# A change to a kernel

A Trainium2 kernel in Tile for eight cores. Each change is traced through the code before it is run; then its result is given, and at the end why.

## The inputs

From the reference program:

~~~python
kernel_name = 'mk_xattn_ffn_d1_seqx_r4_ccf8cf'
~~~

The reference program's inputs, by name, type and shape, before any split over the cores:

~~~text
x: bfloat16 [4, 512, 512]
ctx_1024: bfloat16 [4, 512, 256]
L0_xattn_in_proj_w: bfloat16 [512, 256]
L0_xattn_conv_w: bfloat16 [512, 4]
L0_xattn_conv_b: bfloat16 [512]
L0_xattn_x_proj_w: bfloat16 [48, 512]
L0_xattn_dt_proj_w: bfloat16 [512, 16]
L0_xattn_dt_proj_b: bfloat16 [512]
L0_xattn_A_log: bfloat16 [512, 16]
L0_xattn_D: bfloat16 [512]
L0_ffn_w_gate: bfloat16 [2048, 512]
L0_ffn_w_up: bfloat16 [2048, 512]
L0_ffn_w_down: bfloat16 [512, 2048]
~~~

## The kernel

This version passes the check below.

~~~python
import concourse.bass as bass
from concourse import mybir
F32 = mybir.dt.float32
BF = mybir.dt.bfloat16
AF = mybir.ActivationFunctionType
ALU = mybir.AluOpType
PSUM = bass.MemoryType.PSUM
P = 128
L = 512
NS = 16
CH = 128
NCH = L // CH
SEG = CH + 2
HN = 8
CHUNKS = [(0, 128), (128, 128), (256, 128), (384, 64), (448, 64)]
NK = len(CHUNKS)
LAST = NK - 1
LAT = 180
TICK = 3413.3
T0 = 8408
FILL_FROM = 36000
PATIENCE = 0
GATE_OFF = -10
SAME = 100
START = {"ACT": 18120, "DVE": 17600, "POOL": 12000, "PE": 15300, "SP": 15000, "DMA": 23840}
W_PRIO = [5, 15, 25]
BC_AT = {2: -20, 3: -20}
EXP_OFF = -25
HC_ENG = {(15, 0): "DVE", (15, 1): "DVE"}
BM_POOL = {1: -12, 4: -12, 8: -12}
GT_ENG = {2: "DVE", 3: "DVE", 4: "DVE"}
FPRIO = [60, 100, 130, 145, 160]
RS_BOOST = 20
class Task:
    def __init__(self, eng, dur, fn, deps, prio, lat, dma, ring, tmin, nolat, seq):
        self.eng, self.dur, self.fn, self.deps, self.prio = eng, dur, fn, deps, prio
        self.lat, self.dma, self.ring, self.tmin, self.nolat, self.seq = lat, dma, ring, tmin, nolat, seq
        self.start = self.done = None
class Ring:
    def __init__(self, n):
        self.n, self.order, self.readers = n, [], {}
    def release(self, task, readers):
        self.readers[task] = readers
    def ready(self):
        if len(self.order) < self.n:
            return 0
        readers = self.readers[self.order[-self.n]]
        if any(r.start is None for r in readers):
            return None
        return max(r.done for r in readers)
class Sched:
    def __init__(self, filler=None):
        self.left, self.n, self.filler, self.cols = [], 0, filler, {}
    def pe_time(self, at, cols, count=True):
        while cols > 0:
            k = int((at + T0) // TICK)
            busy = self.cols.get(k - 1, 0) >= 3060
            rate = 1 / 0.833 if not busy else 1.95 if self.cols.get(k - 2, 0) >= 3060 else 2.4
            room = (k + 1) * TICK - T0 - at
            n = min(cols, max(room * rate, 1))
            if count:
                self.cols[k] = self.cols.get(k, 0) + n
            at += n / rate
            cols -= n
        return int(at) + 1
    def fill(self, at):
        if self.filler is None or at < FILL_FROM:
            return
        while at - self.free["PE"] > 350:
            self.filler()
            self.free["PE"] = self.pe_time(self.free["PE"], 128)
    def ring(self, n):
        return Ring(n)
    def add(self, eng, dur, fn, deps, prio, lat=None, dma=None, ring=None, tmin=0, nolat=()):
        self.n += 1
        t = Task(eng, dur, fn, list(deps), prio, LAT if lat is None else lat, dma, ring, tmin, list(nolat), self.n)
        self.left.append(t)
        return t
    def ready(self, t):
        r = t.tmin
        for d in t.deps:
            if d.start is None:
                return None
            r = max(r, d.done + (0 if d in t.nolat else SAME if d.eng == t.eng and not d.dma else d.lat))
        if t.ring is not None:
            k = t.ring.ready()
            if k is None:
                return None
            r = max(r, k)
        return r
    def run(self):
        free = self.free = dict(START)
        log = []
        while self.left:
            first, cand = {}, []
            for t in self.left:
                r = self.ready(t)
                if r is not None:
                    at = max(r, free[t.eng])
                    cand.append((at, t))
                    first[t.eng] = min(first.get(t.eng, at), at)
            pick = {}
            for at, t in cand:
                if at <= first[t.eng] + PATIENCE:
                    key = (t.prio, at, t.seq)
                    if t.eng not in pick or key < pick[t.eng][0]:
                        pick[t.eng] = (key, at, t)
            _, t = min((at, t.seq) for _, at, t in pick.values())
            at, t = next((at, x) for _, at, x in pick.values() if x.seq == t)
            t.start = at
            if t.eng == "PE":
                self.fill(at)
                t.dur = self.pe_time(at, t.dur / 0.833) - at
            free[t.eng] = at + t.dur
            t.done = at + t.dur
            if t.dma:
                free["DMA"] = max(free["DMA"], t.done) + t.dma
                t.done = free["DMA"]
            if t.ring is not None:
                t.ring.order.append(t)
            self.left.remove(t)
            log.append(t)
            t.fn()
        self.log = log
        return max(t.done for t in log)
EPS = 1e-5
GROUPS = [list(range(8))]
def input_shard_spec():
    bat = ("core_a", "core_b")
    all8 = ("core_a", "core_b", "hbm")
    return {
        "x": (bat, None, None),
        "ctx_1024": (bat, None, None),
        "L0_xattn_dt_proj_w": ("hbm", None),
        "L0_xattn_dt_proj_b": ("hbm",),
        "L0_xattn_A_log": ("hbm", None),
        "L0_xattn_D": ("hbm",),
        "L0_ffn_w_gate": (all8, None),
        "L0_ffn_w_up": (all8, None),
        "L0_ffn_w_down": (None, all8),
    }
def kernel(tc, ins, outs):
    nc = tc.nc
    V, S, G, T, SP = nc.vector, nc.scalar, nc.gpsimd, nc.tensor, nc.sync
    out = outs[0]
    from contextlib import ExitStack
    with ExitStack() as es:
        sb = es.enter_context(tc.tile_pool(name="sb", bufs=1))
        w1 = es.enter_context(tc.tile_pool(name="w1", bufs=2))
        pp = es.enter_context(tc.tile_pool(name="pp", bufs=2, space=PSUM))
        py = es.enter_context(tc.tile_pool(name="py", bufs=2, space=PSUM))
        pf = es.enter_context(tc.tile_pool(name="pf", bufs=1, space=PSUM))
        es.enter_context(tc.manual_schedule())
        pr_es = ExitStack()
        pr = pr_es.enter_context(tc.tile_pool(name="pr", bufs=1))
        def t(shape, dt, name):
            return sb.tile(shape, dt, name=name)
        def tp(shape, dt, name):
            return pr.tile(shape, dt, name=name)
        def flat(x):
            return x[:].rearrange("p a b -> p (a b)")
        wgT = t([P, 8, 4 * 256], BF, "wgT")
        wuT = t([P, 8, 4 * 256], BF, "wuT")
        wdT = t([P, 8, 2 * 512], BF, "wdT")
        wgs = t([P, 4, 256], BF, "wgs")
        wus = t([P, 4, 256], BF, "wus")
        wds = t([P, 2, 512], BF, "wds")
        xsend = [t([P, 8, ln // 4], BF, f"xsend{c}") for c, (_, ln) in enumerate(CHUNKS)]
        xrecv = [t([P, 8, ln // 4], BF, f"xrecv{c}") for c, (_, ln) in enumerate(CHUNKS)]
        oshape = [[P, 256]] * 3 + [[64, 256], [32, 512]]
        osend = [t(sh, BF, f"osend{c}") for c, sh in enumerate(oshape)]
        orecv = [t([sh[0], 8, sh[1]], BF, f"orecv{c}") for c, sh in enumerate(oshape)]
        shared = [wgT[:], wuT[:], wdT[:]] + [a[:] for a in xrecv] + [a[:] for a in orecv]
        ctx_sb = tp([P, 4, 256], BF, "ctx_sb")
        W_sb = tp([P, 4, 256], BF, "W_sb")
        cw_sb = tp([P, 4, 4], BF, "cw_sb")
        cb_sb = tp([P, 4], BF, "cb_sb")
        xp_sb = tp([P, 512], BF, "xp_sb")
        dtw_sb = tp([P, 2, P], BF, "dtw_sb")
        al_sb = tp([P, 2, NS], BF, "al_sb")
        dtb_sb = tp([P, 2], BF, "dtb_sb")
        D_sb = t([P, 2], BF, "D_sb")
        xz = tp([P, 2, L], BF, "xz")
        xc = t([P, 4, 256], BF, "xc")
        wg_sb = tp([P, 2, 512], BF, "wg_sb")
        wu_sb = t([P, 2, 512], BF, "wu_sb")
        wd_sb = t([P, 4, 256], BF, "wd_sb")
        ctx_src = ins["ctx_1024"][0].rearrange("(lb p) d -> p lb d", p=P)
        ones = t([P, P], BF, "ones")
        onesd = t([P, P], BF, "onesd")
        ident = t([P, P], BF, "ident")
        V.memset(ones[:], 1.0)
        G.affine_select(
            out=ident[:], in_=ones[:], compare_op=ALU.is_equal, fill=0.0, base=0,
            pattern=[[-1, P]], channel_multiplier=1,
        )
        G.memset(xp_sb[:], 0.0)
        G.memset(dtw_sb[:], 0.0)
        S.preload_act_table_set("exp_and_others")
        SP.dma_start(out=W_sb[:], in_=ins["L0_xattn_in_proj_w"][:, :].rearrange("(et p) d -> p et d", p=P))
        SP.dma_start(out=cw_sb[:], in_=ins["L0_xattn_conv_w"][:, :].rearrange("(et p) k -> p et k", p=P))
        SP.dma_start(out=ctx_sb[:], in_=ctx_src)
        SP.dma_start(out=al_sb[:], in_=ins["L0_xattn_A_log"][:, :].rearrange("(et p) n -> p et n", p=P))
        SP.dma_start(out=wg_sb[:], in_=ins["L0_ffn_w_gate"][:, :].rearrange("(hb p) d -> p hb d", p=P))
        SP.dma_start(out=xp_sb[0:48, :], in_=ins["L0_xattn_x_proj_w"][:, :])
        SP.dma_start(out=cb_sb[:], in_=ins["L0_xattn_conv_b"][:].rearrange("(et p) -> p et", p=P))
        SP.dma_start(out=dtw_sb[:, :, 0:16], in_=ins["L0_xattn_dt_proj_w"][:, :].rearrange("(et p) r -> p et r", p=P))
        SP.dma_start(out=dtb_sb[:], in_=ins["L0_xattn_dt_proj_b"][:].rearrange("(et p) -> p et", p=P))
        hs = SP.snap(SP.partition_id() % 2)
        SP.dma_start(
            out=xz[:], in_=ins["x"][0][bass.ds(hs * 256, 256), :].rearrange("(et p) l -> p et l", p=P)
        )
        hv = V.snap(V.partition_id() % 2)
        SP.dma_start(out=wu_sb[:], in_=ins["L0_ffn_w_up"][:, :].rearrange("(hb p) d -> p hb d", p=P))
        SP.dma_start(out=wd_sb[:], in_=ins["L0_ffn_w_down"][:, :].rearrange("(db p) h -> p db h", p=P))
        SP.dma_start(out=D_sb[:], in_=ins["L0_xattn_D"][:].rearrange("(et p) -> p et", p=P))
        SP.dma_start(
            out=xc[:], in_=ins["x"][0][:, bass.ds(hs * 256, 256)].rearrange("(lb p) e -> p lb e", p=P)
        )
        nsem = 3 + 2 * NK
        cc = es.enter_context(tc.collective(replica_groups=GROUPS, shared_outs=shared, sems=nsem))
        sems = list(cc.sems)
        def bcast(dst, src, sem, **kw):
            inc = cc.remote_dma_broadcast_einops(dst, src, remote_sem=sem, **kw)
            cc.wait_inc(sem, inc, acquire=[dst])
        V.memset(onesd[:], 1.0 / 512.0)
        epst = t([P, 1], F32, "epst")
        V.memset(epst[:], EPS)
        nonesd = t([P, P], BF, "nonesd")
        V.memset(nonesd[:], -1.0 / 512.0)
        xin = tp([P, 4, 3 + L], BF, "xin")
        V.memset(xin[:, :, 0:3], 0.0)
        NAB = 4
        abuf = [t([P, HN, SEG], F32, f"abuf{i}") for i in range(NAB)]
        bbuf = [t([P, HN, SEG], BF, f"bbuf{i}") for i in range(NAB)]
        for i in range(NAB):
            G.memset(abuf[i][:, :, 0:2], 0.0)
            G.memset(bbuf[i][:, :, 0:2], 0.0)
        def late_memsets():
            for i in range(2):
                G.memset(aL[i][:, :, :, 0:2], 0.0)
                for j in range(2):
                    G.memset(bL[i][j][:, :, 0:2], 0.0)
        aL = [t([P, 2, NS, 66], F32, f"aL{i}") for i in range(2)]
        bL = [[t([P, NS, 66], BF, f"bL{i}{j}") for j in range(2)] for i in range(2)]
        mhalf = t([P, 2], F32, "mhalf")
        G.memset(mhalf[:], -0.5)
        nb = [0]
        slots = [(pp, "pro"), (pp, "pro"), (py, "y"), (py, "y"), (pf, "g"), (pf, "g"), (pf, "u"), (pf, "o")]
        def bank(shape, dt):
            pool, tag = slots[nb[0] % 8]
            nb[0] += 1
            return pool.tile(shape, dt, name="bk_" + tag, tag=tag, bufs=2 if tag == "g" else None)
        def transposes(blocks, ncols=1024):
            ps = bank([P, ncols], BF)
            for i, blk in enumerate(blocks):
                T.transpose(ps[:, i * P:(i + 1) * P], blk, ident[:])
            return ps
        ctxT = tp([P, 2, L], BF, "ctxT")
        WT = tp([P, 2, 512], BF, "WT")
        diagw = tp([P, 4, 4, P], BF, "diagw")
        xpT = tp([P, 4, P], BF, "xpT")
        dtT = tp([P, 256], BF, "dtT")
        u = tp([P, 4, L], BF, "u")
        xdbl = t([P, L], BF, "xdbl")
        delta = t([P, 2, L], F32, "delta")
        du = t([P, 2, L], BF, "du")
        uown = t([P, 2, L], BF, "uown")
        Bbc = t([P, 3, NS, CH], BF, "Bbc")
        Cbc = t([P, 3, NS, CH], BF, "Cbc")
        bc_dram = nc.dram_tensor("bc_dram", [NCH, 32, CH], BF)
        HL = 256
        wps = bank([P, P], F32)
        for i in range(26):
            T.matmul(wps[:], ones[:], ones[:], start=True, stop=True)
        for e2 in range(2):
            ps = transposes([W_sb[:, et, db * P:(db + 1) * P] for db in range(2) for et in (2 * e2, 2 * e2 + 1)], 512)
            dst, src = WT[:, :, e2 * 256:e2 * 256 + 256], ps[:].rearrange("p (a b) -> p a b", a=2)
            if e2 == 0:
                S.copy(dst, src)
            else:
                V.tensor_copy(dst, src)
        for lh in range(2):
            ps = transposes([ctx_sb[:, lb, db * P:(db + 1) * P] for db in range(2) for lb in range(2 * lh, 2 * lh + 2)], 512)
            dst, src = ctxT[:, :, lh * 256:lh * 256 + 256], ps[:].rearrange("p (a b) -> p a b", a=2)
            if lh == 1:
                S.copy(dst, src)
            else:
                V.tensor_copy(dst, src)
        def taps(eng, et):
            for k in range(4):
                eng.tensor_scalar(diagw[:, et, k, :], ident[:], cw_sb[:, et, k:k + 1], None, ALU.mult)
        taps(V, 0)
        taps(V, 1)
        taps(G, 3)
        aexp = t([P, 2, NS], F32, "aexp")
        Aneg = t([P, 2, NS], F32, "Aneg")
        S.activation(aexp[:], al_sb[:], AF.Exp)
        G.tensor_scalar(Aneg[:], aexp[:], -1.0, None, ALU.mult)
        def inproj(l0):
            for e2 in range(2):
                ps = bank([P, 2, HL], F32)
                for e in range(2):
                    et = 2 * e2 + e
                    for db in range(2):
                        T.matmul(ps[:, e, :], WT[:, db, et * P:(et + 1) * P], ctxT[:, db, l0:l0 + HL], start=db == 0, stop=db == 1)
                dst = xin[:, 2 * e2:2 * e2 + 2, 3 + l0:3 + l0 + HL]
                if e2 == 0:
                    S.copy(dst, ps[:])
                else:
                    V.tensor_copy(dst, ps[:])
        cb_f = t([P, 4], F32, "cb_f")
        def conv(l0, e2):
            ps = bank([P, 2, HL], F32)
            for e in range(2):
                et = 2 * e2 + e
                for k in range(4):
                    T.matmul(ps[:, e, :], diagw[:, et, k, :], xin[:, et, l0 + k:l0 + k + HL], start=k == 0, stop=k == 3)
            for e in range(2):
                et = 2 * e2 + e
                S.activation(u[:, et, l0:l0 + HL], ps[:, e, :], AF.Silu, bias=cb_f[:, et:et + 1])
        inproj(0)
        taps(V, 2)
        inproj(256)
        S.preload_act_table_set("silu_and_others")
        V.tensor_copy(cb_f[:], cb_sb[:])
        ps = transposes([wg_sb[:, hb, db * P:(db + 1) * P] for db in range(4) for hb in range(2)])
        V.tensor_copy(flat(wgs), ps[:])
        bcast(wgT[:], flat(wgs), sems[0], repeat="R p f -> S p R f")
        st = t([P, 2, 6], F32, "st")
        mv = t([P, 2, 2], F32, "mv")
        for et in range(2):
            V.bn_stats(st[:, et, :], xz[:, et, :])
        for et in range(2):
            V.bn_aggr(mv[:, et, :], st[:, et, :])
        ve = t([P, 2], F32, "ve")
        rstd = t([P, 2], F32, "rstd")
        V.tensor_scalar(ve[:], mv[:, :, 1], EPS, None, ALU.add)
        G.tensor_tensor(rstd[:], ve[:], mhalf[:, 0:2], ALU.pow)
        ps = transposes([xp_sb[:, et * P:(et + 1) * P] for et in range(4)], 512)
        V.tensor_copy(flat(xpT), ps[:])
        ps = transposes([dtw_sb[:, et, :] for et in range(2)], 256)
        V.tensor_copy(dtT[:], ps[:])
        zt = xz
        sz = t([P, 2, L], BF, "sz")
        dtb_f = t([P, 2], F32, "dtb_f")
        V.tensor_copy(dtb_f[:], dtb_sb[:])
        conv(0, 0)
        conv(0, 1)
        conv(256, 0)
        def xproj(l0):
            ps = bank([P, HL], F32)
            for et in range(4):
                T.matmul(ps[:], xpT[:, et, :], u[:, et, l0:l0 + HL], start=et == 0, stop=et == 3)
            V.tensor_copy(xdbl[:, l0:l0 + HL], ps[:])
        def bounce(src, c0):
            SP.dma_start(
                out=bc_dram[c0:c0 + 2, :, :].rearrange("c n l -> n c l"), in_=src.rearrange("n (c l) -> n c l", c=2),
            )
        def dtproj(l0):
            ps = bank([P, 2, HL], F32)
            for et in range(2):
                T.matmul(ps[:, et, :], dtT[:, et * P:(et + 1) * P], xdbl[:, l0:l0 + HL], start=True, stop=True)
            return ps
        def softplus(ps, l0):
            for et in range(2):
                S.activation(delta[:, et, l0:l0 + HL], ps[:, et, :], AF.Softplus, bias=dtb_f[:, et:et + 1])
        def own(l0):
            V.tensor_copy(uown[:, :, l0:l0 + HL], u[:, bass.ds(hv * 2, 2), l0:l0 + HL])
        def mkdu(l0):
            V.tensor_tensor(du[:, :, l0:l0 + HL], delta[:, :, l0:l0 + HL], uown[:, :, l0:l0 + HL], ALU.mult)
        def load_bc(c, which):
            if which == 0:
                SP.dma_start(out=Bbc[:, c % 3, :, :], in_=bc_dram[c, 0:16, :].partition_broadcast(P))
            else:
                SP.dma_start(out=Cbc[:, c % 3, :, :], in_=bc_dram[c, 16:32, :].partition_broadcast(P))
        for et in range(2):
            V.tensor_scalar(zt[:, et, :], xz[:, et, :], mv[:, et, 0:1], rstd[:, et:et + 1], ALU.subtract, ALU.mult)
        xproj(0)
        bounce(xdbl[16:48, 0:256], 0)
        load_bc(0, 0)
        load_bc(0, 1)
        load_bc(1, 0)
        load_bc(1, 1)
        S.activation(flat(sz), flat(zt), AF.Silu)
        conv(256, 1)
        S.preload_act_table_set("softplus")
        pe0 = dtproj(0)
        xproj(256)
        pe1 = dtproj(256)
        softplus(pe0, 0)
        softplus(pe1, 256)
        S.preload_act_table_set("exp_and_others")
        own(0)
        own(256)
        mkdu(0)
        slots_ = [(c, et, hf * HN, HN) for c in range(NCH - 1) for et in range(2) for hf in range(2)]
        slots_ += [(c, et, 0, NS) for c in (NK - 2, NK - 1) for et in range(2)]
        def abv(g):
            c, et, n0, nn = slots_[g]
            if nn == HN:
                return abuf[g % NAB][:], bbuf[g % NAB][:]
            return aL[et][:, c - (NK - 2), :, :], bL[et][c - (NK - 2)][:]
        def exps(j, lo=0, hi=HN):
            c, et, hf = j // 4, (j % 4) // 2, j % 2
            for n in range(lo, hi):
                nn = hf * HN + n
                src = delta[:, et, c * CH:(c + 1) * CH]
                if c < NCH - 1:
                    dst = abuf[j % NAB][:, n, 2:]
                else:
                    dst, src = aL[et][:, :, nn, 2:], src.rearrange("p (a b) -> p a b", a=2)
                S.activation(dst, src, AF.Exp, scale=Aneg[:, et, nn:nn + 1])
        def bcv(buf, g):
            c, et, n0, nn = slots_[g]
            l0, ln = CHUNKS[c]
            return buf[:, (l0 // CH) % 3, n0:n0 + nn, l0 % CH:l0 % CH + ln]
        def bmul(g, eng, half=None):
            c, et, n0, nn = slots_[g]
            l0, ln = CHUNKS[c]
            lo, hi = (0, nn) if half is None else (half * nn // 2, (half + 1) * nn // 2)
            eng.tensor_tensor(
                abv(g)[1][:, lo:hi, 2:], du[:, et, l0:l0 + ln].unsqueeze(1).to_broadcast([P, hi - lo, ln]), bcv(Bbc, g)[:, lo:hi, :], ALU.mult,
            )
        mkdu(256)
        xT = t([P, 2, L], BF, "xT")
        xd2 = t([P, 2, CH], BF, "xd2")
        diagD = t([P, 2, P], BF, "diagD")
        wgv = wgT[:].rearrange("p r (d h) -> p r d h", d=4)
        wuv = wuT[:].rearrange("p r (d h) -> p r d h", d=4)
        wdv = wdT[:].rearrange("p r (h d) -> p r h d", h=2)
        def mk_diagD():
            for et in range(2):
                V.tensor_scalar(diagD[:, et, :], ident[:], D_sb[:, et:et + 1], None, ALU.mult)
        pr_es.close()
        wk = es.enter_context(tc.tile_pool(name="wk", bufs=2, reuse_waits="tile"))
        def centred(c):
            r = xrecv[c]
            tk = CHUNKS[c][1] // 8
            def rt(i):
                return r[:].rearrange("p (b i) t -> p b i t", i=2).rearrange("p b h (e t) -> p b (h e) t", e=2)[:, :, i, :]
            xcp = pp.tile([P, 4, 4, tk], F32, name="xcp", tag="pro")
            T.matmul(xcp[:], ident[:], flat(r), start=True, stop=False)
            for j in range(4):
                T.matmul(xcp[:], nonesd[:], rt(j).unsqueeze(2).to_broadcast([P, 4, 4, tk]), start=False, stop=j == 3)
            return xcp
        def flat3(x):
            return x[:].rearrange("p a b c -> p (a b c)")
        def squares(xcp, tk):
            sq = wk.tile([P, 4, 4 * tk], BF, name="sq", tag="sq")
            S.activation(sq[:].rearrange("p d (b t) -> p b d t", b=4), xcp[:], AF.Square)
            xcn = wk.tile([P, 4, 4, tk], BF, name="xcn", tag="xcn")
            S.copy(flat3(xcn), flat3(xcp))
            return sq, xcn
        def scaled(xcn, rb, tk):
            xn = wk.tile([P, 4, 4, tk], BF, name="xn", tag="xn")
            V.tensor_tensor(xn[:], xcn[:], rb.rearrange("p (b t) -> p b t", b=4).unsqueeze(2).to_broadcast([P, 4, 4, tk]), ALU.mult)
            return xn
        def proj(ps, wv, xn, blocks):
            for i, H in enumerate(blocks):
                for d in range(4):
                    T.matmul(ps[:, i, :], wv[:, H // 2, d, (H % 2) * P:(H % 2 + 1) * P], xn[:, :, d, :], start=d == 0, stop=d == 3)
        def down(o, gt, tok, blocks, last):
            for i, H in enumerate(blocks):
                for d in range(4):
                    T.matmul(
                        o[:, :, d, :], wdv[:, H // 2, H % 2, d * P:(d + 1) * P], gt[:, i * tok:(i + 1) * tok],
                        start=False, stop=last and d == 3 and i == len(blocks) - 1,
                    )
        def residual(o, c):
            T.matmul(o[:], ident[:], flat(xrecv[c]), start=True, stop=False)
        def gather(c):
            bcast(orecv[c][:], osend[c][:], sems[3 + NK + c], repeat="R p f -> S p R f")
        def store(c, engs):
            l0, ln = CHUNKS[c]
            tk = ln // 8
            nq = 512 // oshape[c][1]
            i = 0
            for k in range(nq):
                for b in range(4):
                    engs[i % len(engs)].dma_start(
                        out=out[b, l0:l0 + ln, :].rearrange("(R t) (k d) -> t R k d", t=tk, k=nq)[:, :, k, :],
                        in_=orecv[c][k * 4 * tk + b * tk:k * 4 * tk + b * tk + tk, :, :],
                    )
                    i += 1
        ybank = py.tile([P, 4, CH], F32, name="ybank", tag="y")
        fbank = py.tile([P, 512], F32, name="fbank", tag="y")
        sch = Sched(lambda: T.matmul(fbank[:, 0:P], ones[:], ident[:], start=True, stop=True))
        add = sch.add
        hcs, ys, hh, st_ = {}, {}, {}, {}
        ring_h, ring_hc, ring_y, ring_pp = sch.ring(3), sch.ring(3), sch.ring(4), sch.ring(2)
        ring_g, ring_u, ring_o = sch.ring(2), sch.ring(1), sch.ring(1)
        rings_wk = {}
        def wring(tag, n=2):
            return rings_wk.setdefault(tag, sch.ring(n))
        NB = len(slots_)
        def pe_transposes(key, blocks):
            def fn():
                st_[key] = transposes(blocks)
            return fn
        t_wu0 = add("PE", 870, pe_transposes("wu", [wu_sb[:, hb, db * P:(db + 1) * P] for db in range(4) for hb in range(2)]), [], -30)
        t_wd0 = add("PE", 870, pe_transposes("wd", [wd_sb[:, db, hb * P:(hb + 1) * P] for hb in range(2) for db in range(4)]), [], -29)
        t_xt0 = add("PE", 870, pe_transposes("xT", [xc[:, lb, et * P:(et + 1) * P] for et in range(2) for lb in range(4)]), [], -28)
        t_wu1 = add("ACT", 947, lambda: S.copy(flat(wus), st_["wu"][:]), [t_wu0], W_PRIO[0])
        t_wd1 = add("ACT", 947, lambda: S.copy(flat(wds), st_["wd"][:]), [t_wd0], W_PRIO[1])
        t_xT = add("ACT", 947, lambda: S.copy(flat(xT), st_["xT"][:]), [t_xt0], W_PRIO[2])
        t_wu2 = add("POOL", 60, lambda: bcast(wuT[:], flat(wus), sems[1], repeat="R p f -> S p R f"), [t_wu1], -20, dma=5825, lat=1400)
        t_dD = add("DVE", 326, mk_diagD, [], 2)
        t_lm = add("POOL", 300, late_memsets, [], -60)
        t_exp, t_bm, t_scan, t_hc, t_carry, t_acc, t_gate = {}, {}, {}, {}, {}, {}, {}
        t_bc = {0: ([], []), 1: ([], [])}
        prio = lambda g, d=0: 10 * g + d
        def mk_wd2():
            return add("POOL", 60, lambda: bcast(wdT[:], flat(wds), sems[2], repeat="R p f -> S p R f"), [t_wd1, t_a2a[0]], -20, dma=5825, lat=1400)
        def mk_late(c):
            free = [] if c == 2 else [t_wd2]
            a = add("POOL", 230, lambda: G.tensor_copy(xd2[:, c % 2, :], xdbl[:, c * CH:(c + 1) * CH]), free, prio(BC_AT[c]), tmin=0)
            b = add("SP", 360, lambda: SP.dma_start(out=bc_dram[c, :, :], in_=xd2[16:48, c % 2, :]), [a], prio(BC_AT[c]), dma=91, lat=1900)
            return b
        def mk_late2(c, b, bdeps, cdeps):
            tb = add("SP", 360, lambda: load_bc(c, 0), [b] + bdeps, prio(BC_AT[c], 1), dma=1589, lat=1000)
            tc_ = add("SP", 360, lambda: load_bc(c, 1), [b] + cdeps, prio(BC_AT[c], 2), dma=1589, lat=1000)
            t_bc[c] = ([tb], [tc_])
        def do_scan(g):
            c, et, n0, nn = slots_[g]
            ln = CHUNKS[c][1]
            a, b = abv(g)
            h = hh[g] = wk.tile([P, nn, ln + 2], BF, name="h", tag="h", bufs=3)
            V.tensor_tensor_scan(
                h[:].rearrange("p n s -> p (n s)"), a.rearrange("p n s -> p (n s)"),
                b.rearrange("p n s -> p (n s)"), 0.0, ALU.mult, ALU.add,
            )
        def do_hc(g, part, eng):
            c, et, n0, nn = slots_[g]
            if part == 0:
                hcs[g] = wk.tile([P, nn, CHUNKS[c][1]], BF, name="hc", tag="hc", bufs=3)
            lo, hi = part * nn // 2, (part + 1) * nn // 2
            eng.tensor_tensor(hcs[g][:, lo:hi, :], hh[g][:, lo:hi, 2:], bcv(Cbc, g)[:, lo:hi, :], ALU.mult)
        def do_carry(g):
            c, et, n0, nn = slots_[g]
            ln = CHUNKS[c][1]
            h = hh[g]
            if g < 8:
                G.tensor_copy(bbuf[g % NAB][:, :, 1], h[:, :, ln + 1])
            elif g < 12:
                G.tensor_copy(bL[et][0][:, n0:n0 + nn, 1], h[:, :, ln + 1])
            else:
                G.tensor_copy(bL[et][1][:, :, 1], h[:, :, ln + 1])
        def do_acc(g, part):
            c, et, n0, nn = slots_[g]
            l0, ln = CHUNKS[c]
            if n0 == 0 and part == 0:
                ys[c, et] = ybank[:, (2 * c + et) % 4, 0:ln]
                T.matmul(ys[c, et], diagD[:, et, :], uown[:, et, l0:l0 + ln], start=True, stop=False)
            lo, hi = part * nn // 2, (part + 1) * nn // 2
            for n in range(lo, hi):
                T.matmul(ys[c, et], ident[:], hcs[g][:, n, :], start=False, stop=n0 + n == NS - 1)
        def do_gate1(c, et):
            l0, ln = CHUNKS[c]
            gt = st_["gt", c, et] = wk.tile([P, ln], BF, name="gt", tag="gt")
            V.tensor_tensor(gt[:], ys[c, et], sz[:, et, l0:l0 + ln], ALU.mult)
        def do_gate2(c, et):
            l0, ln = CHUNKS[c]
            V.tensor_tensor(
                xsend[c][:].rearrange("p s (e t) -> p s e t", e=2)[:, :, et, :],
                st_["gt", c, et][:].rearrange("p (s t) -> p s t", s=8),
                xT[:, et, l0:l0 + ln].rearrange("p (s t) -> p s t", s=8), ALU.add,
            )
        lsrc = {}
        t_a2a = {}
        for g in range(NB):
            c, et, n0, nn = slots_[g]
            l0, ln = CHUNKS[c]
            ch = l0 // CH
            if g == 4:
                t_wd2 = mk_wd2()
            if g in (8, 12):
                b = mk_late(ch)
                old = [x for x in range(4)] if ch == 3 else []
                mk_late2(ch, b, [y for x in old for y in t_bm[x]], [y for x in old for y in t_hc[x]])
            js = [g] if g < 12 else {12: [12, 13], 13: [14, 15]}.get(g, [])
            for j in js:
                dep = [t_scan[j - 4]] if 4 <= j < 12 else [t_lm] if j >= 12 else []
                t_exp[j] = [
                    add("ACT", 586, lambda j=j, k=k: exps(j, 2 * k, 2 * k + 2), dep, prio(g, EXP_OFF)) for k in range(4)
                ]
            if g < 12:
                ed = t_exp[g]
            else:
                ed = t_exp[12 + 2 * et] + t_exp[13 + 2 * et]
            bd = ([t_scan[g - 4]] if 4 <= g < 12 else [t_lm] if g >= 12 else []) + t_bc[ch][0]
            tb0 = 20060 if g < 4 else 23250 if g < 8 else 0
            if g in BM_POOL:
                b1 = add("POOL", 1107, lambda g=g: bmul(g, G, 0), bd, prio(g, BM_POOL[g]), tmin=tb0)
                t_bm[g] = [b1, add("POOL", 1107, lambda g=g: bmul(g, G, 1), bd + [b1], prio(g, BM_POOL[g]), tmin=tb0, nolat=[b1])]
            else:
                t_bm[g] = [add("DVE", 602, lambda g=g: bmul(g, V), bd, prio(g, -12), tmin=tb0)]
            if g < 4:
                cr = []
            elif g < 12:
                cr = [t_carry[g - 4]]
            elif g < 14:
                cr = [t_carry[8 + 2 * et], t_carry[9 + 2 * et]]
            else:
                cr = [t_carry[g - 2]]
            t_scan[g] = add("DVE", 2216 if nn == HN else 2249, lambda g=g: do_scan(g), ed + t_bm[g] + cr, prio(g), ring=ring_h)
            t_hc[g] = []
            for part in range(2):
                e = HC_ENG.get((g, part), "POOL")
                t_hc[g].append(add(
                    e, 1107 if e == "POOL" else 335, lambda g=g, part=part, e=e: do_hc(g, part, G if e == "POOL" else V),
                    [t_scan[g]] + t_bc[ch][1] + ([t_hc[g][0]] if part else []), prio(g, 3), ring=ring_hc if part == 0 else None,
                    tmin=22000 if g < 4 else 24900 if g < 8 else 0, nolat=[t_hc[g][0]] if part else [],
                ))
            rel = list(t_hc[g])
            if g < 14:
                t_carry[g] = add("POOL", 137, lambda g=g: do_carry(g), [t_scan[g]] + ([t_lm] if g >= 8 else []), prio(g, 1))
                rel.append(t_carry[g])
            ring_h.release(t_scan[g], rel)
            first = n0 == 0
            for part in range(2):
                d = [t_hc[g][part]] + ([t_dD] + t_acc.get(g - 1, []) if first and part == 0 else [t_acc[g][0]] if part else t_acc[g - 1])
                t_acc.setdefault(g, []).append(add(
                    "PE", int(.833 * ln * (nn // 2 + (first and part == 0))), lambda g=g, part=part: do_acc(g, part), d, prio(g, -200),
                    ring=ring_y if first and part == 0 else None,
                ))
                if first and part == 0:
                    ystart = t_acc[g][0]
            ring_hc.release(t_hc[g][0], t_acc[g])
            if n0 + nn == NS:
                g2 = add("DVE", 270 + int(1.74 * ln), lambda c=c, et=et: (do_gate1(c, et), do_gate2(c, et)), t_acc[g] + [t_xT], prio(g, GATE_OFF))
                ring_y.release(ystart, [g2])
                t_gate[c, et] = g2
                if et == 1:
                    t_a2a[c] = add(
                        "POOL", 60, lambda c=c: bcast(xrecv[c][:], xsend[c][:], sems[3 + c], rearrange="R p S f -> S p R f"),
                        [t_gate[c, 0], t_gate[c, 1]], prio(g, -50), dma=180, lat=1400,
                    )
        W_RDY = [t_wu2, t_wd2]
        t_out = []
        def build_ffn(c, pr0):
            tk = CHUNKS[c][1] // 8
            tok = 4 * tk
            f = tok / 64
            npass = tok // 32
            nblk = 16 // npass
            s = {}
            cnt = [0]
            def p():
                cnt[0] += 1
                return pr0 + cnt[0] * .01
            def wt(key, shape, dt=BF, tag=None, bufs=None):
                s[key] = wk.tile(shape, dt, name=tag or key, tag=tag or key, **({"bufs": bufs} if bufs else {}))
                return s[key]
            pdma = [t_a2a[c]]
            def f_xcp():
                s["xcp"] = centred(c)
            a_xcp = add("PE", int(.833 * 1280 * f), f_xcp, pdma, p(), ring=ring_pp)
            def f_sq():
                S.activation(wt("sq", [P, 4, tok])[:].rearrange("p d (b t) -> p b d t", b=4), s["xcp"][:], AF.Square)
            a_sq = add("ACT", int(80 + 265 * f), f_sq, [a_xcp], p(), ring=wring("sq"))
            def f_xcn():
                S.copy(flat3(wt("xcn", [P, 4, 4, tk])), flat3(s["xcp"]))
            a_xcn = add("ACT", int(80 + 265 * f), f_xcn, [a_xcp], p(), ring=wring("xcn"))
            ring_pp.release(a_xcp, [a_sq, a_xcn])
            def f_var():
                s["var"] = pp.tile([P, tok], F32, name="var", tag="pro")
                for i in range(4):
                    T.matmul(s["var"][0:tok, 0:1], s["sq"][:, i, :], onesd[:, 0:1], start=i == 0, stop=i == 3)
            a_var = add("PE", 120, f_var, [a_sq], p(), ring=ring_pp)
            wring("sq").release(a_sq, [a_var])
            def f_vee():
                V.tensor_scalar(wt("vee", [tok, 1], F32)[:], s["var"][0:tok, 0:1], EPS, None, ALU.add)
            a_vee = add("DVE", 70, f_vee, [a_var], p(), ring=wring("vee"))
            ring_pp.release(a_var, [a_vee])
            def f_rs():
                G.tensor_tensor(wt("rs", [tok, 1], F32)[:], s["vee"][:], mhalf[0:tok, 0:1], ALU.pow)
                G.tensor_scalar(wt("dg", [tok, tok])[:], ident[0:tok, 0:tok], s["rs"][:, 0:1], None, ALU.mult)
            a_dg = add("POOL", 505 + 300, f_rs, [a_vee], p() - RS_BOOST, ring=wring("dg"))
            wring("vee").release(a_vee, [a_dg])
            def f_rb():
                s["rb"] = pp.tile([P, tok], F32, name="rb", tag="pro")
                T.matmul(s["rb"][:], ones[0:tok, :], s["dg"][:], start=True, stop=True)
            a_rb = add("PE", 60, f_rb, [a_dg], p(), ring=ring_pp)
            wring("dg").release(a_dg, [a_rb])
            def f_xn():
                s["xn"] = scaled(s["xcn"], s["rb"][:], tk)
            a_xn = add("DVE", int(70 + 267 * f), f_xn, [a_rb, a_xcn], p(), ring=wring("xn"))
            ring_pp.release(a_rb, [a_xn])
            wring("xcn").release(a_xcn, [a_xn])
            def f_proj(kind, q, part):
                half = nblk // 2
                if part == 0:
                    s[kind, q] = (
                        pf.tile([P, nblk, tok], F32, name="g", tag="g", bufs=2) if kind == "g" else pf.tile([P, nblk, tok], F32, name="up", tag="u")
                    )
                for i in range(part * half, part * half + half):
                    H = q * nblk + i
                    wv = wgv if kind == "g" else wuv
                    for d in range(4):
                        T.matmul(
                            s[kind, q][:, i, :], wv[:, H // 2, d, (H % 2) * P:(H % 2 + 1) * P], s["xn"][:, :, d, :], start=d == 0, stop=d == 3,
                        )
            def f_th(q):
                S.activation(wt(("th", q), [P, 512], tag="fth")[:], flat(s["g", q]), AF.Tanh, scale=0.5)
            def f_uc(q):
                S.activation(wt(("uc", q), [P, 512], tag="uc")[:], flat(s["u", q]), AF.Copy, scale=0.5)
            def f_sg(q):
                V.scalar_tensor_tensor(wt(("sg", q), [P, 512], tag="sg")[:], s["th", q][:], 1.0, flat(s["g", q]), ALU.add, ALU.mult)
            def f_gt(q, e):
                e.tensor_tensor(wt(("gated", q), [P, 512], tag="gated")[:], s["sg", q][:], s["uc", q][:], ALU.mult)
            last_proj = []
            a_gt = {}
            for q in range(npass):
                pj = {}
                for kind, rg in (("g", ring_g), ("u", ring_u)):
                    a = add("PE", 853, lambda kind=kind, q=q: f_proj(kind, q, 0), [a_xn] + ([t_wu2] if kind == "u" else []), p(), ring=rg)
                    b = add("PE", 853, lambda kind=kind, q=q: f_proj(kind, q, 1), [a], p(), nolat=[a])
                    pj[kind] = (a, b)
                    last_proj.append(b)
                a_th = add("ACT", 478, lambda q=q: f_th(q), [pj["g"][1]], p(), ring=wring("fth"))
                a_uc = add("ACT", 478, lambda q=q: f_uc(q), [pj["u"][1]], p(), ring=wring("uc"))
                ring_u.release(pj["u"][0], [a_uc])
                a_sg = add("DVE", 602, lambda q=q: f_sg(q), [a_th], p(), ring=wring("sg"))
                ring_g.release(pj["g"][0], [a_sg])
                wring("fth").release(a_th, [a_sg])
                e = GT_ENG.get(c, "POOL")
                a_gt[q] = add(e, 1107 if e == "POOL" else 335, lambda q=q, e=e: f_gt(q, G if e == "POOL" else V), [a_sg, a_uc], p(), ring=wring("gated"))
                wring("sg").release(a_sg, [a_gt[q]])
                wring("uc").release(a_uc, [a_gt[q]])
            wring("xn").release(a_xn, last_proj)
            def f_down(q, part):
                if q == 0 and part == 0:
                    s["o"] = pf.tile([P, 4, 4, tk], F32, name="o", tag="o")
                    residual(s["o"], c)
                half = nblk // 2
                for i in range(part * half, part * half + half):
                    H = q * nblk + i
                    for d in range(4):
                        T.matmul(
                            s["o"][:, :, d, :], wdv[:, H // 2, H % 2, d * P:(d + 1) * P], s["gated", q][:, i * tok:(i + 1) * tok],
                            start=False, stop=H == 15 and d == 3,
                        )
            prev = None
            for q in range(npass):
                ds = []
                for part in range(2):
                    x = add(
                        "PE", 853 + (220 if prev is None else 0), lambda q=q, part=part: f_down(q, part),
                        [a_gt[q], t_wd2] + ([prev] if prev else []), p(), ring=ring_o if prev is None else None, nolat=[prev] if prev else [],
                    )
                    if prev is None:
                        o_first = x
                    prev = x
                    ds.append(x)
                wring("gated").release(a_gt[q], ds)
            def f_x3():
                wt("x3", [P, 4, tok])
                if c == LAST:
                    S.copy(s["x3"][:].rearrange("p d (b t) -> p d b t", b=4), s["o"][:].rearrange("p b d t -> p d b t"))
                    return
                for h in range(2):
                    S.copy(
                        s["x3"][:, h::2, :].rearrange("p e (b t) -> p e b t", b=4),
                        s["o"][:, :, 2 * h:2 * h + 2, :].rearrange("p b e t -> p e b t"),
                    )
            a_x3 = add("ACT", 460, f_x3, [prev], p(), ring=wring("x3"))
            ring_o.release(o_first, [a_x3])
            def f_tr():
                s["tr"] = pp.tile([P, 512], BF, name="tr", tag="pro")
                if c == LAST:
                    for d in range(4):
                        T.transpose(s["tr"][0:tok, d * P:(d + 1) * P], s["x3"][:, d, :], ident[:])
                    return
                for q in range(2):
                    T.transpose(s["tr"][0:2 * tok, q * P:(q + 1) * P], s["x3"][:, 2 * q:2 * q + 2, :].rearrange("p a k -> p (a k)"), ident[:])
            a_tr = add("PE", 214, f_tr, [a_x3], p(), ring=ring_pp)
            wring("x3").release(a_x3, [a_tr])
            a_os = add("ACT", 340, lambda: S.copy(osend[c][:], s["tr"][0:osend[c].shape[0], 0:osend[c].shape[1]]), [a_tr], p())
            ring_pp.release(a_tr, [a_os])
            a_ga = add("POOL", 60, lambda: gather(c), [a_os], p(), dma=1460, lat=1400)
            t_out.append(add("SP", 2880, lambda: store(c, [SP, S] if c == LAST else [SP]), [a_ga], p()))
        for c in range(NK):
            build_ffn(c, FPRIO[c])
        sch.run()
~~~

## The check

Each version is built for the chip and then run in the instruction-level simulator with its race detector on. The run must end, and the outputs must be finite and agree with the reference within bounds. A version can fail by a data race, a semaphore race, a deadlock, NaN or inf, wrong values, a read of memory that it has not written, or a refusal by the build. The simulator fills memory that was never written with NaN and refuses most reads of bytes that still belong to an earlier tile. Tile gives a tile its slot at its first write; tiles of one tag take their slots in the order in which the code first writes them, while other ready work may be reordered; a deadlock over slots is found when the kernel is built.

## Change 1, to the kernel above

~~~diff
--- before.py
+++ after.py
@@ -21,6 +21,7 @@
 FILL_FROM = 36000
 PATIENCE = 0
 GATE_OFF = -10
+GATE_POOL = (0, 1, 2)
 SAME = 100
 START = {"ACT": 18120, "DVE": 17600, "POOL": 12000, "PE": 15300, "SP": 15000, "DMA": 23840}
 W_PRIO = [5, 15, 25]
@@ -167,7 +168,7 @@
         wds = t([P, 2, 512], BF, "wds")
         xsend = [t([P, 8, ln // 4], BF, f"xsend{c}") for c, (_, ln) in enumerate(CHUNKS)]
         xrecv = [t([P, 8, ln // 4], BF, f"xrecv{c}") for c, (_, ln) in enumerate(CHUNKS)]
-        oshape = [[P, 256]] * 3 + [[64, 256], [32, 512]]
+        oshape = [[P, 256]] * 3 + [[32, 512]] * 2
         osend = [t(sh, BF, f"osend{c}") for c, sh in enumerate(oshape)]
         orecv = [t([sh[0], 8, sh[1]], BF, f"orecv{c}") for c, sh in enumerate(oshape)]
         shared = [wgT[:], wuT[:], wdT[:]] + [a[:] for a in xrecv] + [a[:] for a in orecv]
@@ -239,10 +240,9 @@
         def late_memsets():
             for i in range(2):
                 G.memset(aL[i][:, :, :, 0:2], 0.0)
-                for j in range(2):
-                    G.memset(bL[i][j][:, :, 0:2], 0.0)
+                G.memset(bL[i][:, :, 0:2], 0.0)
         aL = [t([P, 2, NS, 66], F32, f"aL{i}") for i in range(2)]
-        bL = [[t([P, NS, 66], BF, f"bL{i}{j}") for j in range(2)] for i in range(2)]
+        bL = [t([P, NS, 66], BF, f"bL{i}") for i in range(2)]
         mhalf = t([P, 2], F32, "mhalf")
         G.memset(mhalf[:], -0.5)
         nb = [0]
@@ -400,7 +400,7 @@
             c, et, n0, nn = slots_[g]
             if nn == HN:
                 return abuf[g % NAB][:], bbuf[g % NAB][:]
-            return aL[et][:, c - (NK - 2), :, :], bL[et][c - (NK - 2)][:]
+            return aL[et][:, c - (NK - 2), :, :], bL[et][:]
         def exps(j, lo=0, hi=HN):
             c, et, hf = j // 4, (j % 4) // 2, j % 2
             for n in range(lo, hi):
@@ -471,18 +471,22 @@
             T.matmul(o[:], ident[:], flat(xrecv[c]), start=True, stop=False)
         def gather(c):
             bcast(orecv[c][:], osend[c][:], sems[3 + NK + c], repeat="R p f -> S p R f")
-        def store(c, engs):
+        def store(c):
             l0, ln = CHUNKS[c]
             tk = ln // 8
             nq = 512 // oshape[c][1]
-            i = 0
+            if nq == 1:
+                SP.dma_start(
+                    out=out[:, l0:l0 + ln, :].rearrange("b (t R) d -> b t (R d)", R=8),
+                    in_=orecv[c][:].rearrange("p R d -> p (R d)").rearrange("(b t) f -> b t f", b=4),
+                )
+                return
             for k in range(nq):
                 for b in range(4):
-                    engs[i % len(engs)].dma_start(
-                        out=out[b, l0:l0 + ln, :].rearrange("(R t) (k d) -> t R k d", t=tk, k=nq)[:, :, k, :],
+                    SP.dma_start(
+                        out=out[b, l0:l0 + ln, :].rearrange("(t R) (k d) -> t R k d", t=tk, k=nq)[:, :, k, :],
                         in_=orecv[c][k * 4 * tk + b * tk:k * 4 * tk + b * tk + tk, :, :],
                     )
-                    i += 1
         ybank = py.tile([P, 4, CH], F32, name="ybank", tag="y")
         fbank = py.tile([P, 512], F32, name="fbank", tag="y")
         sch = Sched(lambda: T.matmul(fbank[:, 0:P], ones[:], ident[:], start=True, stop=True))
@@ -543,9 +547,9 @@
             if g < 8:
                 G.tensor_copy(bbuf[g % NAB][:, :, 1], h[:, :, ln + 1])
             elif g < 12:
-                G.tensor_copy(bL[et][0][:, n0:n0 + nn, 1], h[:, :, ln + 1])
+                G.tensor_copy(bL[et][:, n0:n0 + nn, 1], h[:, :, ln + 1])
             else:
-                G.tensor_copy(bL[et][1][:, :, 1], h[:, :, ln + 1])
+                G.tensor_copy(bL[et][:, :, 1], h[:, :, ln + 1])
         def do_acc(g, part):
             c, et, n0, nn = slots_[g]
             l0, ln = CHUNKS[c]
@@ -559,12 +563,12 @@
             l0, ln = CHUNKS[c]
             gt = st_["gt", c, et] = wk.tile([P, ln], BF, name="gt", tag="gt")
             V.tensor_tensor(gt[:], ys[c, et], sz[:, et, l0:l0 + ln], ALU.mult)
-        def do_gate2(c, et):
+        def do_gate2(c, et, eng=V):
             l0, ln = CHUNKS[c]
-            V.tensor_tensor(
+            eng.tensor_tensor(
                 xsend[c][:].rearrange("p s (e t) -> p s e t", e=2)[:, :, et, :],
-                st_["gt", c, et][:].rearrange("p (s t) -> p s t", s=8),
-                xT[:, et, l0:l0 + ln].rearrange("p (s t) -> p s t", s=8), ALU.add,
+                st_["gt", c, et][:].rearrange("p (t s) -> p s t", s=8),
+                xT[:, et, l0:l0 + ln].rearrange("p (t s) -> p s t", s=8), ALU.add,
             )
         lsrc = {}
         t_a2a = {}
@@ -588,7 +592,7 @@
                 ed = t_exp[g]
             else:
                 ed = t_exp[12 + 2 * et] + t_exp[13 + 2 * et]
-            bd = ([t_scan[g - 4]] if 4 <= g < 12 else [t_lm] if g >= 12 else []) + t_bc[ch][0]
+            bd = ([t_scan[g - 4]] if 4 <= g < 12 else [t_scan[g - 2]] if g >= 14 else [t_lm] if g >= 12 else []) + t_bc[ch][0]
             tb0 = 20060 if g < 4 else 23250 if g < 8 else 0
             if g in BM_POOL:
                 b1 = add("POOL", 1107, lambda g=g: bmul(g, G, 0), bd, prio(g, BM_POOL[g]), tmin=tb0)
@@ -628,8 +632,15 @@
                     ystart = t_acc[g][0]
             ring_hc.release(t_hc[g][0], t_acc[g])
             if n0 + nn == NS:
-                g2 = add("DVE", 270 + int(1.74 * ln), lambda c=c, et=et: (do_gate1(c, et), do_gate2(c, et)), t_acc[g] + [t_xT], prio(g, GATE_OFF))
-                ring_y.release(ystart, [g2])
+                if c in GATE_POOL:
+                    g1 = add("DVE", 70 + int(1.04 * ln), lambda c=c, et=et: do_gate1(c, et), t_acc[g], prio(g, GATE_OFF), ring=wring("gt"))
+                    ring_y.release(ystart, [g1])
+                    g2 = add("POOL", 90 + int(2 * ln), lambda c=c, et=et: do_gate2(c, et, G), [g1, t_xT], prio(g, -50))
+                    wring("gt").release(g1, [g2])
+                else:
+                    g2 = add("DVE", 270 + int(1.74 * ln), lambda c=c, et=et: (do_gate1(c, et), do_gate2(c, et)), t_acc[g] + [t_xT], prio(g, GATE_OFF), ring=wring("gt"))
+                    wring("gt").release(g2, [g2])
+                    ring_y.release(ystart, [g2])
                 t_gate[c, et] = g2
                 if et == 1:
                     t_a2a[c] = add(
@@ -756,7 +767,7 @@
                 wring("gated").release(a_gt[q], ds)
             def f_x3():
                 wt("x3", [P, 4, tok])
-                if c == LAST:
+                if c >= NK - 2:
                     S.copy(s["x3"][:].rearrange("p d (b t) -> p d b t", b=4), s["o"][:].rearrange("p b d t -> p d b t"))
                     return
                 for h in range(2):
@@ -768,7 +779,7 @@
             ring_o.release(o_first, [a_x3])
             def f_tr():
                 s["tr"] = pp.tile([P, 512], BF, name="tr", tag="pro")
-                if c == LAST:
+                if c >= NK - 2:
                     for d in range(4):
                         T.transpose(s["tr"][0:tok, d * P:(d + 1) * P], s["x3"][:, d, :], ident[:])
                     return
@@ -779,7 +790,7 @@
             a_os = add("ACT", 340, lambda: S.copy(osend[c][:], s["tr"][0:osend[c].shape[0], 0:osend[c].shape[1]]), [a_tr], p())
             ring_pp.release(a_tr, [a_os])
             a_ga = add("POOL", 60, lambda: gather(c), [a_os], p(), dma=1460, lat=1400)
-            t_out.append(add("SP", 2880, lambda: store(c, [SP, S] if c == LAST else [SP]), [a_ga], p()))
+            t_out.append(add("SP", 360 if c >= NK - 2 else 2880, lambda: store(c), [a_ga], p()))
         for c in range(NK):
             build_ffn(c, FPRIO[c])
         sch.run()
~~~

### Trace

1. The diff, in order.
 - `GATE_POOL = (0, 1, 2)` is a new constant.
 - `oshape[3]` goes from [64, 256] to [32, 512], so `osend3` and `orecv3` change shape.
 - `bL` goes from four tiles to two, one per `et`. `late_memsets`, `abv` and `do_carry` follow.
 - `store` changes its token order to `(t R)`. For `nq == 1` it becomes one DMA on SP, and the `engs` argument goes.
 - `do_gate2` takes an engine and reads `gt` and `xT` as `(t s)`.
 - `bd` for g >= 14 waits on `t_scan[g - 2]`.
 - The gate splits into a DVE and a POOL task for chunks 0 to 2, with a `gt` ring.
 - `f_x3` and `f_tr` use the four-transpose branch for c = 3 as well.
 - The store task durations change.

2. Space. `orecv3` grows from 4096 to 8192 bytes per partition and `osend3` from 512 to 1024. `bL` falls from 4 x 2112 to 2 x 2112. The net is +4608 - 4224 = +384 bytes.
 - `sb` after the change: weights 55296; `xsend` and `xrecv` 4096; `osend` 3584; `orecv` 28672; `D_sb` 32; `xc`, `wu_sb`, `wd_sb` 6144; four [P, P] constants 1024; `epst` 32; `abuf` 16640; `bbuf` 8320; `aL` 16896; `bL` 4224; `mhalf` 32; `xdbl` 1024; `delta` 4096; `du` and `uown` 4096; `Bbc` and `Cbc` 24576; statistics and small tiles 480; `sz` 2048; `xT` 2048; `xd2` and `diagD` 1024. The sum is 184384.
 - `pr` adds 27840 (`ctx_sb`, `W_sb`, `xz`, `wg_sb`, `ctxT`, `WT` at 2048 each; `xin` 4128; `diagw` and `u` 4096 each; `xp_sb` and `xpT` 1024 each; `dtw_sb` and `dtT` 512 each; small tiles 160). The total is 212224, against about 208 KiB. It fits with about 600 bytes spare.
 - `wk` opens after `pr_es.close()`: `h` 6336, `hc` 6144, `sq`, `xcn`, `xn` 3072, `vee`, `rs`, `dg` 384, four FFN tags 8192, `x3` 1024, `gt` 512, which is 25664. That is below `pr`, so it fits.

3. Does one `bL[et]` survive two chunks?
 - g = 12 (c = 3, et = 0): `bmul` writes columns 2 on, after `t_lm`. Column 1 comes from carries 8 and 9, rows 0:8 and 8:16. `cr` for g = 12 lists both; g = 13 lists 10 and 11.
 - Scan 12 then reads `bL[0]`. g = 14: `bd` holds `t_scan[12]`, so its multiply is emitted after the scan. Carry 12 writes column 1 and depends on `t_scan[12]`. Scan 14 has `t_carry[12]` in `cr`. g = 15 pairs with 13 the same way.
 - Emission order is therefore read then overwrite, and the waits come from tile tracking. Carry 12 on POOL and multiply 14 on DVE touch column 1 and columns 2 on, which are disjoint.

4. Is column 0 still zero, and is `t_lm` lost for g = 14? Column 0 is written only by `G.memset(bL[i][:, :, 0:2], 0.0)`. `t_lm` precedes multiply 12, hence scan 12, hence multiply 14. Carries 8 to 11 also list `t_lm`, so the memset cannot erase them.

5. Is the POOL gate legal? `do_gate1` stays on DVE and reads `ys` in PSUM. `do_gate2` with `G` reads `gt` and `xT` and writes `xsend`, all SBUF. The Trainium skill's PSUM page bars GpSimd from PSUM, and no operand is there.
 - `ring_y.release(ystart, [g1])` releases after the only PSUM reader.
 - `xT` is written by `t_xT`, which g2 lists.

6. Can the `gt` slots lock up? The tag has two buffers and the ring has n = 2. The first two g1 (c = 0, et 0 and 1) are free. The third (c = 1, et 0) needs g2 of the first to have started, and that g2 needs only g1 and `t_xT`. For c = 3 and 4 the same task allocates and reads, with `release(g2, [g2])`. Reader emission precedes reuse, and no cycle forms.

7. Do the tokens land where the store expects?
 - Chunk 0: ln = 128, `(t s)` with s = 8 gives t = 16, and token 8t + s goes to slot s, so core R holds tokens 8t + R. The FFN treats each token alone.
 - Store: `"(t R) (k d) -> t R k d"` with t = 16 gives [16, 8, 256]. The source is rows `k*64 + b*16` for 16 rows, [16, 8, 256]. Last slice: k = 1, b = 3, rows 112 to 127. `x` enters through `xT` in the same order, so the residual matches.

8. Chunk 3: ln = 64, tk = 8, tok = 32. `x3` is [P, 4, 32]. Each transpose writes `tr[0:32, d*P:(d+1)*P]`, d = 0 to 3, 512 BF columns = 1024 bytes in one bank. The `osend` copy reads [32, 512], all written, with even runs. Rows are b*8 + t and columns are d in natural order, equal to chunk 4.

9. The single store. `out[:, l0:l0+64, :]` becomes [4, 8, 4096] in `b t (R d)`. R has stride 512 and d has stride 1, so they merge. The source is `orecv` [32, 4096] split as `(b t) f -> b t f`, [4, 8, 4096], so row b*8 + t, column R*512 + d lands at out[b, l0 + 8t + R, d]. Element order agrees.
 - The split leaves dim 0 stepping 8 partitions and dim 1 stepping one. The Trainium skill's page "DMA: Bandwidth & Descriptors" warns that a non-leading dim stepping whole partitions builds and mis-addresses on the chip. Here the two partition dims are adjacent and uniform (8 x 1 = 8), so they fold into one step of 32 partitions, unlike its permuted example. Whether the lowering folds them is not in the printed lines. Read by flat indexing the pattern is exact. This stays open as the main risk.

10. Store and synchronisation neighbours. Chunk 4's store no longer issues from ACT. `gather` still uses `sems[3 + NK + c]` once per chunk, and `wait_inc` acquires `orecv[c]` before the store's task. The semaphore count is 3 + 2*5 = 13, unchanged. `xsend` is written by POOL for chunks 0 to 2 and by DVE for chunks 3 and 4, and read by the broadcast, whose task lists both gates.

11. Weighing. The `bL` sharing, the `gt` ring, the layout and the space all close by lines. The riskiest new access is the partition-split source in the `nq == 1` store. Its element order closes by `"(b t) f -> b t f"`, with wrong values as the alternative if only dim 0 selects partitions. The forecast is a pass.

Verdict before the run: it passes the check (chance of passing: 75 in 100).

### Result

The version read memory that it had not written, or went out of bounds.

~~~text
concourse.bass_interp.WorkerFailure: Worker process crashed during simulation: 1 (exit code 1), 3 (exit code 1), 5 (exit code 1), 7 (exit code 1), 8 (exit code 1)
Worker 1 raised ValueError: orecv3_138: access pattern [[32768, 4], [1, 32768]] at element offset 0, with 2-byte elements, spans bytes [0, 65536) of each partition, counted from the tensor's first byte there, but the tensor's bytes there are [0, 8192). On trn2 a run past the end does not wrap into the next partition: it lands on whatever is allocated after the tensor in the same one. Keep the access inside the tensor, or allocate one tensor that covers the whole range
(The other workers' errors are in this exception's `raised`, and on stderr.)
~~~

## Trying a fix

Step 9 left this open: `"(b t) f -> b t f"` splits the partitions of `orecv3`. Worker 1's count 4 with step 32768 is `b`; its run of 32768 elements merges 8 rows of 4096, 65536 bytes against 8192. One DMA per `b` keeps partitions in dim 0, chunk 4 included.

~~~diff
--- before.py
+++ after.py
@@ -476,10 +476,4 @@
             tk = ln // 8
             nq = 512 // oshape[c][1]
-            if nq == 1:
-                SP.dma_start(
-                    out=out[:, l0:l0 + ln, :].rearrange("b (t R) d -> b t (R d)", R=8),
-                    in_=orecv[c][:].rearrange("p R d -> p (R d)").rearrange("(b t) f -> b t f", b=4),
-                )
-                return
             for k in range(nq):
                 for b in range(4):
~~~

For `nq == 1` the loop now issues four DMAs on SP, each reading 8 whole partitions of [8, 512] and writing tokens 8t + R. Both narrow chunks use it, and the layout, space and semaphores stay as changed. The 360 in the store task is only an estimate, and no other task depends on it. What remains is a fault that the crash hid, in the shared `bL` or the gates; their orderings close by the listed dependencies. Chance of passing: 88 in 100.

The patched version passed the check.

The pass confirms the four sliced stores for both narrow chunks, and that the other hunks pass the check together; none was tested alone, and nothing ran on a chip. The patch cures the fault without adding order. It gives up the single store per narrow chunk. The store task's 360, the same figure as one DMA elsewhere, now stands for four and could be 1440; it is only an estimate.

## Why change 1 failed

In an SBUF source of a DMA only dim 0 selects partitions, and every later step stays inside one partition, as the Trainium skill's "DMA: Bandwidth & Descriptors" states. The message gives the consequence: a run past the end does not wrap into the next partition. Before the change the loop sliced `orecv[c]` by rows for each `b`, so dim 0 walked adjacent partitions and the later dims stayed inside a row.

A chip would be harmed (not run). The skill page says such a pattern builds and runs but mis-addresses. The t = 0 row of each `b` would be right, and the other 28 of 32 rows would come from whatever follows in the partition.

The trace in hindsight. Step 9 went wrong. It reached the right line and cited the right warning, then set it aside: "the two partition dims are adjacent and uniform (8 x 1 = 8), so they fold into one step of 32 partitions". It wrote the steps in partitions, not in elements. In elements the middle dim is also contiguous with the innermost one, so a merge can leave a partition dim inside the run. Even unmerged, a non-leading dim stepped whole partitions, which the cited page rules out.

"Read by flat indexing the pattern is exact" used the very reading that the rule on dim 0 excludes. Step 11 then let element order close the access, although step 9 had left the addressing open. It named wrong values as the alternative, where the check refused the access as out of bounds.

On recount the byte totals in step 2 hold (184384, 27840, 25664), as do the 13 semaphores. Steps 3, 4, 6, 7 and 8 agree with the code, and the patched version keeps the lines that they rest on.

To carry over. When a DMA's SBUF operand is rearranged so that its partition dim is split, write each dim's step and count in elements, and check that the dims after the first, taken together, stay inside one row of the tensor. A merged run of step 1 can pass the row's end although no later step is as long as a row. Matching element order with the DRAM side does not establish the address.
